# A change to a kernel

A Trainium2 kernel in raw Bass for eight cores. Each change is traced through the code before it is run; then its result is given, and at the end why.

## The inputs

From the reference program:

~~~python
kernel_name = 'mk_sandwich_d1_jaxref_1024_7cdbbc'
def setup_inputs(seed: int = 0):
    np.random.seed(seed)
    _w = jnp.asarray
    def _L0_attn_setup():
        import jax, jax.numpy as jnp
        import numpy as np
        KERNEL_SIZE = 16
        def _pad_amounts(kernel_size):
            side = (kernel_size - 1) // 2
            if (kernel_size - 1) % 2:
                return (side, side + 1)
            return (side, side)
        key = jax.random.key(seed)
        k1, k2, k3, k4 = jax.random.split(key, 4)
        B, T, H = (4, 2048, 1024)
        inputs = jax.random.normal(k1, (B, T, H), dtype=jnp.float32)
        w1 = jax.random.normal(k2, (H, H), dtype=jnp.float32) / np.sqrt(H)
        w2 = jax.random.normal(k3, (H, H), dtype=jnp.float32) / np.sqrt(H)
        v = jax.random.normal(k4, (H, 1), dtype=jnp.float32) / np.sqrt(H)
        return {'inputs': inputs, 'w1': w1, 'w2': w2, 'v': v}
    _L0_attn_in = _L0_attn_setup()
    def _L0_ffn_setup():
        import jax, jax.numpy as jnp
        import numpy as np
        H = 1024
        E = 8
        K = 2
        I = 1408
        B, S = (2, 1024)
        def _moe_forward(x, w_router, wg, wu, wd, wg_s, wu_s, wd_s):
            b, s, h = x.shape
            xf = x.reshape(-1, h)
            scores = jax.nn.softmax(xf @ w_router.T, axis=-1)
            topk_w, topk_idx = jax.lax.top_k(scores, K)
            topk_w = topk_w / (topk_w.sum(axis=-1, keepdims=True) + 1e-20)
            cw = (jax.nn.one_hot(topk_idx, E, dtype=xf.dtype) * topk_w[..., None]).sum(axis=1)
            g = jnp.einsum('th,ehi->tei', xf, wg)
            u = jnp.einsum('th,ehi->tei', xf, wu)
            eo = jnp.einsum('tei,eih->teh', jax.nn.silu(g) * u, wd)
            y = jnp.einsum('te,teh->th', cw, eo)
            y = y + jax.nn.silu(xf @ wg_s) * (xf @ wu_s) @ wd_s
            return y.reshape(b, s, h)
        key = jax.random.key(seed)
        ks = jax.random.split(key, 8)
        sc = 0.02
        return {'x': jax.random.normal(ks[0], (B, S, H), dtype=jnp.float32), 'w_router': jax.random.normal(ks[1], (E, H), dtype=jnp.float32) * sc, 'wg': jax.random.normal(ks[2], (E, H, I), dtype=jnp.float32) * sc, 'wu': jax.random.normal(ks[3], (E, H, I), dtype=jnp.float32) * sc, 'wd': jax.random.normal(ks[4], (E, I, H), dtype=jnp.float32) * sc, 'wg_s': jax.random.normal(ks[5], (H, I), dtype=jnp.float32) * sc, 'wu_s': jax.random.normal(ks[6], (H, I), dtype=jnp.float32) * sc, 'wd_s': jax.random.normal(ks[7], (I, H), dtype=jnp.float32) * sc}
    _L0_ffn_in = _L0_ffn_setup()
    _d = {
        "L0_attn_inputs": _L0_attn_in["inputs"],
        "L0_attn_w1": _L0_attn_in["w1"],
        "L0_attn_w2": _L0_attn_in["w2"],
        "L0_attn_v": _L0_attn_in["v"],
        "L0_ffn_w_router": _L0_ffn_in["w_router"],
        "L0_ffn_wg": _L0_ffn_in["wg"],
        "L0_ffn_wu": _L0_ffn_in["wu"],
        "L0_ffn_wd": _L0_ffn_in["wd"],
        "L0_ffn_wg_s": _L0_ffn_in["wg_s"],
        "L0_ffn_wu_s": _L0_ffn_in["wu_s"],
        "L0_ffn_wd_s": _L0_ffn_in["wd_s"],
    }
    _x0 = _d["L0_attn_inputs"]
    _d["L0_attn_inputs"] = jax.random.normal(jax.random.fold_in(jax.random.key(seed), 1), (8, 2048, 1024), dtype=_x0.dtype)
    del _x0
    return _d
~~~

## The kernel

This version passes the check below. Parts that the changes do not touch are left out, as marked.

~~~python
import numpy as np
from contextlib import ExitStack
import concourse.bass as bass
import concourse.mybir as mybir
from concourse.alu_op_type import AluOpType as A
from concourse.bass_utils import run_bass_kernel_spmd
F32 = mybir.dt.float32
BF16 = mybir.dt.bfloat16
F16 = mybir.dt.float16
U32 = mybir.dt.uint32
AX = mybir.AxisListType.X
AF = mybir.ActivationFunctionType
EPS = 1e-5
KW = 16
T, H, I, E = 2048, 1024, 1408, 8
TT = T // 128
HC = H // 128
IC = I // 128
NSP = T // 512
NJ = (2 * T - 1) // 128 + E
# ... lines 21 to 33 left out
M0 = 8
M1 = M0 + NJ
XR = 6
FORDER = [0, 1, 2, 3, 8, 9, 10, 11, 4, 5, 6, 7, 12, 13, 14, 15]
FGROUPS = [(0, 4), (4, 8), (8, 12), (12, 15), (15, 16)]
C_P, C_M, C_LE, C_J, C_E, C_R, C_BASE, C_T, C_BIT, NCST = 0, 1, 17, 81, 120, 128, 136, 144, 160, 168
HG = [(0, 512), (512, 512)]
GW = 4
NARG = 3
XW, PW = 640, 544
NX0 = 9
# ... lines 45 to 50 stand in the diff
    "t_win", "t_q", "t_p", "v_arg", "s_tanh", "t_sc", "v_scf", "t_sct", "v_sct",
    "v_nmx", "s_exp", "v_ub", "t_utr", "v_wtb", "t_band", "v_bev", "s_z", "v_x2", "st_x2",
    "cv_0", "cv_1", "cv_2", "cv_3", "cv_4", "cv_5",
# ... lines 54 to 56 left out
    "v_var3", "s_sqrt3", "v_aff3", "s_xm", "t_xt", "v_xe", "t_lg", "v_lgm", "s_rexp", "v_oh",
    "t_rk", "v_pos", "st_xm0", "st_xm1", "st_xm2", "st_xm3", "st_xm4", "st_xm5", "v_tab", "v_xs0", "ld_iota", "v_ohc", "t_lst", "v_lst", "t_sel", "v_idx",
# ... lines 59 to 68 left out
    for _ in range(n):
        next(gen, None)
def build_program():
# ... lines 72 to 76 left out
    d_wrt = nc.dram_tensor("wrt", [H, E], F32, kind="ExternalInput").ap()
# ... lines 78 to 80 left out
    d_iota = nc.dram_tensor("iota", [128, 128], F32, kind="ExternalInput").ap()
# ... lines 82 to 89 left out
    d_xm = nc.dram_tensor("xm_d", [T, H], BF16, kind="Internal").ap()
    d_ysh = nc.dram_tensor("ysh_d", [M0 * 128, H], F32, kind="Internal").ap()
    d_eo = nc.dram_tensor("eo_d", [NJ * 128, H], F32, kind="Internal").ap()
    with ExitStack() as ctx:
        en = ctx.enter_context
        S = {n: en(nc.semaphore(n)) for n in SEMS}
        idf = en(nc.sbuf_tensor("idf", [128, 128], F32))
        idb = en(nc.sbuf_tensor("idb", [128, 128], BF16))
        trib = en(nc.sbuf_tensor("trib", [128, 128], BF16))
        cst = en(nc.sbuf_tensor("cst_s", [128, NCST], F32))
        onesb = en(nc.sbuf_tensor("onesb", [128, 128], BF16))
        wrt = en(nc.sbuf_tensor("wrtb", [128, HC * E], BF16))
        stat = {k: en(nc.sbuf_tensor("st_" + k, [128, TT], F32))
# ... lines 103 to 107 left out
        with ExitStack() as actx:
            aen = actx.enter_context
            x2 = aen(nc.sbuf_tensor("x2", [128, TT * H], F32))
# ... lines 111 to 148 left out
        ohr = [at(XM0 + 6144 + i * 256, f"ohr{i}", [128, 128], F16) for i in range(4)]
# ... lines 150 to 153 left out
        xmfm = [en(nc.sbuf_tensor(f"xmfm{g}", [128, HC * 512], BF16)) for g in range(NSP)]
        hsh = en(nc.sbuf_tensor("hsh", [128, IC * 512], BF16))
        xm = [en(nc.sbuf_tensor(f"xm{i}", [128, H], BF16)) for i in range(XR)]
        yo = [en(nc.sbuf_tensor(f"yo{i}", [128, H], F32)) for i in range(2)]
        sg = [en(nc.sbuf_tensor(f"sg{i}", [128, 512], BF16)) for i in range(2)]
        fin = {k: en(nc.sbuf_tensor("fin_" + k, [128, TT], F32)) for k in ["m", "r", "a"]}
        fagg = en(nc.sbuf_tensor("fagg", [128, 2], F32))
        cnt = en(nc.sbuf_tensor("cnt", [128, E], F32))
        oh = [en(nc.sbuf_tensor(f"oh{k}", [128, TT * E], F32)) for k in range(2)]
        wk = [en(nc.sbuf_tensor(f"wk{k}", [128, TT], F32)) for k in range(2)]
        posf = [en(nc.sbuf_tensor(f"posf{k}", [128, TT], F32)) for k in range(2)]
        sloti = [en(nc.sbuf_tensor(f"sloti{k}", [128, TT], U32)) for k in range(2)]
        idxx = en(nc.sbuf_tensor("idxx", [128, NJ], U32))
        idxw = en(nc.sbuf_tensor("idxw", [128, NJ], U32))
# ... lines 168 to 178 stand in the diff
        pg = [en(nc.psum_tensor(f"pg{i}", [128, 512], F32)) for i in range(2)]
        pu = [en(nc.psum_tensor(f"pu{i}", [128, 512], F32)) for i in range(2)]
        po = [en(nc.psum_tensor(f"po{i}", [128, 512], F32)) for i in range(2)]
        ptx = en(nc.psum_tensor("ptx", [128, 1024], BF16))
        pth = en(nc.psum_tensor("pth", [128, 512], F32))
        pthb = pth[:, 0:512].bitcast(BF16)
# ... lines 185 to 190 left out
        xm_tp = d_xm.rearrange("(tt p) h -> p tt h", p=128)
# ... lines 192 to 223 left out
        def sync_program(e):
# ... lines 225 to 229 left out
            def store_weights(row, q, sem):
                e.dma_start(out=d_wb[q][row * 128:(row + 1) * 128, :],
                            in_=wbuf[1][:, PBASE[q]:PBASE[q] + PIECE[q]]).then_inc(S[f"{sem}{q}"], 16)
            for tau in range(TT):
                e.wait_ge(S["v_x2"], tau + 1)
                e.dma_start(out=x2_tp[:, tau, :], in_=x2[:, tau * H:(tau + 1) * H]).then_inc(
                    S["st_x2"], 16)
            attention_over(e)
            e.wait_ge(S["s_z"], TT)
            e.dma_start(out=iota[:], in_=d_iota).then_inc(S["ld_iota"], 16)
            for q in range(NP):
# ... lines 241 to 247 stand in the diff
                dst = ysh_tp[:, m, :] if m < M0 else eo_tp[:, block_of(m - M0), :]
                e.dma_start(out=dst, in_=yo[m % 2][:]).then_inc(S[f"st_y{m % 2}"], 16)
# ... lines 250 to 279 left out
        def gpsimd_program(e):
            e.dma_start(out=idb[:], in_=d_id).then_inc(S["ld_const"], 16)
            e.dma_start(out=onesb[:], in_=d_ones).then_inc(S["ld_const"], 16)
            e.dma_start(out=trib[:], in_=d_tri).then_inc(S["ld_const"], 16)
# ... lines 284 to 286 left out
            e.dma_start(out=wrt[:], in_=d_wrt.rearrange("(c p) j -> p c j", p=128)).then_inc(
# ... lines 288 to 297 left out
            def cast_in(b, row, q, sem):
# ... lines 299 to 316 left out
            def load(s, q):
                b, i = buf_of(s), s // 2
                n = 2 * i if i <= 3 else NCAST + 1
                if q == 0 and s % 2 == 0 and i <= 3:
                    for row in (n - 2, n - 1):
                        e.wait_ge(S[f"cv_{row}"], 16 * NP)
                if s == 3:
                    e.wait_ge(S[f"st_l{q}"], 16)
                e.indirect_dma_start(
# ... lines 326 to 329 left out
                    bounds_check=bc_w[n], oob_is_err=False).then_inc(S[f"lw{q}_{b}"], 16)
# ... lines 331 to 334 left out
            e.wait_ge(S["s_xm"], TT)
            e.wait_ge(S["st_x2"], 16 * TT)
            for q in range(NP):
                cast_in(0, R_FIRST, q, f"ld_e{q}")
            e.wait_ge(S["t_u"], IC)
            for i in range(3):
                r = e.memset(xs[i][:], 0.0)
            r.then_inc(S["v_xs0"], 1)
            for q in range(3):
                e.wait_ge(S["t_u"], (IC + 4, IC + 8, N0)[q])
# ... lines 345 to 348 left out
            for i in range(XR):
                e.wait_ge(S[f"st_xm{i}"], 16 * xm_uses(i))
            for j in range(3):
                gather(j)
            e.wait_ge(S["t_o"], 2 * M0)
# ... lines 354 to 356 left out
            for s in range(NJ):
# ... lines 358 to 361 left out
                for q in (0, 1, 3, 2):
                    if q == 3:
                        if s and next_of(s - 1) is not None:
                            e.wait_ge(S["t_o"], 2 * (M0 + s))
# ... lines 366 to 373 left out
                if s == NJ - 2:
                    e.wait_ge(S["t_o"], 2 * (M0 + s))
# ... lines 376 to 388 left out
        def tensor_program(e):
# ... lines 390 to 423 left out
            def score(sp, i):
# ... lines 425 to 434 left out
                r.then_inc(S["t_sc"], 1)
            def turn_scores(sp):
                e.wait_ge(S["v_scf"], sp + 1)
                e.wait_ge(S["v_p"], HC * min(sp + 2, NSP))
# ... lines 439 to 503 left out
            def wait_po(m, hh):
                if 1 <= m <= M1:
# ... lines 506 to 553 stand in the diff
                for ic in range(IC):
                    n = n0 + ic
# ... lines 556 to 560 left out
                    for k in range(HC):
                        o = PBASE[q] + k * w + c0
                        r = e.matmul(pg[n % 2][:, 0:512], wb[:, o:o + 128],
                                     xmfm[g][:, k * 512:(k + 1) * 512],
# ... lines 565 to 573 left out
                    step(slots)
                ld(3)
                e.wait_ge(S["v_h"], n0 + IC)
                for j in range(4):
                    for hh in range(2):
                        wait_po(m0 + j, hh)
                        for ic in range(IC):
                            r = e.matmul(po[hh][:, 0:512],
                                         hsh[:, ic * 512 + j * 128: ic * 512 + (j + 1) * 128],
                                         wb[:, DBASE + ic * H + hh * 512: DBASE + ic * H + hh * 512 + 512],
# ... lines 584 to 592 stand in the diff
                pass
            def wait_w(j, q):
                if j == 0:
                    e.wait_ge(S[f"ld_e{q}"], 16)
                elif j < NJ - 1:
                    e.wait_ge(S[f"lw{q}_{j % 2}"], 16 * ((j + 1) // 2))
# ... lines 599 to 628 left out
            def down(j):
                wait_w(j, 3)
                e.wait_ge(S["v_ht"], 3 * j + 3)
                for hh in range(2):
                    wait_po(M0 + j, hh)
# ... lines 634 to 638 left out
            def x_transpose(j):
# ... lines 640 to 642 left out
                else:
                    e.wait_ge(S["v_xe"], TT)
# ... lines 645 to 667 left out
        def scalar_program(e):
            n_sqrt = 0
            def sqrt(ap):
# ... lines 671 to 673 left out
                e.activation(ap, ap, AF.Sqrt).then_inc(S["s_sqrt"], 1)
            def norm1(tau):
                e.wait_ge(S["v_aff"], 1 if tau < NX0 else 2)
                e.activation(xn[:, tau * H:(tau + 1) * H], x2[:, tau * H:(tau + 1) * H],
                             AF.Identity, bias=stat["a1"][:, tau:tau + 1],
                             scale=stat["r1"][:, tau:tau + 1]).then_inc(S["s_xn"], 1)
            def query(sp, c):
                n = sp * HC + c
                e.wait_ge(S["t_q"], n + 1)
                e.activation(qw[sp % 2][:, c * 512:(c + 1) * 512], pq[0][:, 0:512],
                             AF.Identity).then_inc(S["s_q"], 1)
# ... lines 685 to 690 left out
            def norm2(tau):
                e.wait_ge(S["v_aff"], 3 + tau // 4)
                z = bbuf[:, (tau % 4) * H:(tau % 4 + 1) * H]
                e.activation(z, z, AF.Identity, bias=stat["a2"][:, tau:tau + 1],
                             scale=stat["r2"][:, tau:tau + 1]).then_inc(S["s_z"], 1)
# ... lines 696 to 700 left out
            for sp in range(NSP):
                for i in range(NQ):
# ... lines 703 to 705 left out
                    if sp == 0:
                        if i == 17:
                            sqrt(stat["r1"][:, NX0:TT])
                        if 18 <= i < 18 + TT - NX0:
                            norm1(NX0 + i - 18)
                    else:
                        if i == 4:
                            weights(sp - 1)
                        if i == 21:
                            sqrt(stat["r2"][:, sp * 4 - 4:sp * 4])
                        if 25 <= i <= 28:
# ... lines 717 to 751 stand in the diff
                    e.wait_ge(S["v_h"], n - 1)
                e.activation(sg[n % 2][:, 0:w], pg[n % 2][:, 0:w], AF.Silu).then_inc(S["s_silu"], 1)
            def evict(m):
                if m >= 2:
                    e.wait_ge(S[f"st_y{m % 2}"], 16 * (m // 2))
                for hh in range(2):
# ... lines 758 to 766 stand in the diff
                    step(slots)
                for j in range(4):
                    evict(4 * g + j)
                    step(slots)
            for _ in slots:
                pass
            for j in range(NJ):
                silu(N0 + 3 * j, CH[0][1])
                silu(N0 + 3 * j + 1, CH[1][1])
                if j:
                    evict(M0 + j - 1)
                silu(N0 + 3 * j + 2, CH[2][1])
            evict(M0 + NJ - 1)
            def last_root(f):
                for n, (lo, hi) in enumerate(FGROUPS):
                    if f == hi - 1:
                        e.wait_ge(S["v_varf"], f + 1)
                        e.activation(fin["r"][:, lo:hi], fin["r"][:, lo:hi], AF.Sqrt).then_inc(
                            S["s_sqrtf"], 1)
            def last_norm(f):
                e.wait_ge(S["v_afff"], group_of(f) + 1)
                e.activation(yb[f % 8][:], yb[f % 8][:], AF.Identity, bias=fin["a"][:, f:f + 1],
                             scale=fin["r"][:, f:f + 1]).then_inc(S["s_norm"], 1)
# ... lines 790 to 805 left out
        def vector_program(e):
            n_var = 0
            def ln_stats(srcs, mkey, vkey, tau):
                for ci, src in enumerate(srcs):
                    e.bn_stats(bnb[:, ci * 6:(ci + 1) * 6], src)
                e.drain()
                e.bn_aggr(agg[:], bnb[:, 0:12])
                e.drain()
                e.tensor_copy(stat[mkey][:, tau:tau + 1], agg[:, 0:1])
                e.tensor_copy(stat[vkey][:, tau:tau + 1], agg[:, 1:2])
                e.drain()
            def variance(k, lo, hi):
                nonlocal n_var
                n_var += 1
                e.tensor_scalar(stat["r" + k][:, lo:hi], stat["v" + k][:, lo:hi], EPS, None,
                                op0=A.add).then_inc(S["v_var"], 1)
            def affine(k, lo, hi, n):
# ... lines 823 to 826 left out
                e.scalar_tensor_tensor(stat["a" + k][:, lo:hi], stat["m" + k][:, lo:hi], -1.0, rr,
                                       op0=A.mult, op1=A.mult).then_inc(S["v_aff"], 1)
                e.drain()
            def x2_halves(tau):
                return [x2[:, tau * H + s0: tau * H + s0 + wd] for s0, wd in HG]
# ... lines 832 to 853 left out
            def add(sp, i):
# ... lines 855 to 857 left out
                if n >= NARG:
                    e.wait_ge(S["t_sc"], n - NARG + 1)
# ... lines 860 to 862 left out
                e.tensor_tensor(arg[n % NARG].rearrange("p (c t) -> p c t", t=512),
                                pjw3[sp % 2][:, cs, 9 + k:521 + k], qw3[sp % 2][:, cs, :],
                                op=A.add).then_inc(S["v_arg"], 1)
            def take_scores(sp):
                e.wait_ge(S["t_sc"], (sp + 1) * NQ)
# ... lines 868 to 871 left out
            def maxima(sp):
# ... lines 873 to 879 left out
                e.tensor_scalar(smx[:, 4:8], smx[:, 0:4], -1.0, None, op0=A.mult).then_inc(
# ... lines 881 to 899 left out
            def spread(g):
                if g >= 2:
                    e.wait_ge(S["t_utr"], g - 1)
                e.tensor_tensor(uw[g % 2][:, 121:265].rearrange("p (a k) -> p a k", k=KW),
                                rot[0][:, g % 4, 0:KW].unsqueeze(1).to_broadcast([128, 9, KW]),
                                band[:].rearrange("p (a k) -> p a k", k=KW),
                                op=A.mult).then_inc(S["v_ub"], 1)
# ... lines 907 to 918 left out
            def residual(tau):
                e.wait_ge(S["s_z"], tau + 1)
                e.tensor_tensor(x2[:, tau * H:(tau + 1) * H], x2[:, tau * H:(tau + 1) * H],
                                bbuf[:, (tau % 4) * H:(tau % 4 + 1) * H], op=A.add).then_inc(
# ... lines 923 to 937 left out
            for sp in range(NSP):
                for i in range(NQ):
# ... lines 940 to 972 left out
                    if sp + 1 < NSP:
                        if 11 <= i <= 29 and i % 3 == 2:
# ... lines 975 to 980 stand in the diff
            spread(TT - 4)
            for g in range(TT - 4, TT):
# ... lines 983 to 1072 stand in the diff
                    e.tensor_scalar(row, pf, 1.0 / 128, 127.0 / 256, op0=A.mult, op1=A.subtract)
                    e.drain()
                    e.tensor_scalar(row, row, 12582912.0, None, op0=A.add)
                    e.drain()
                    e.tensor_scalar(row, row, 12582912.0, None, op0=A.subtract)
# ... lines 1078 to 1091 stand in the diff
                row, b = tj[:, 2 * NJ:3 * NJ], tj[:, 3 * NJ:4 * NJ]
                e.tensor_scalar(sel[:], row, cst[:, C_P:C_P + 1], None, op0=A.is_equal)
                e.wait_ge(S["t_lst"], 2 * TT)
                e.tensor_copy(lst[:], pth[:, 0:128]).then_inc(S["v_lst"], 1)
                e.drain()
                e.wait_ge(S["t_sel"], 1)
                e.tensor_scalar(b, pth[:, 0:NJ], 0.0, BIG, op0=A.is_equal, op1=A.mult)
                e.drain()
                e.scalar_tensor_tensor(idxx[:], pth[:, 0:NJ], -1.0, b, op0=A.add, op1=A.add).then_inc(
                    S["v_idx"], 1)
                e.drain()
            def tables():
                c, en_, st = te[:, 0:8], te[:, 8:16], te[:, 16:24]
                o3 = tb.rearrange("p (j b) -> p j b", b=E)
                t3 = tb[:, 0:128].rearrange("p (b m) -> p b m", m=16)
# ... lines 1107 to 1113 left out
                t3 = tb[:, 0:64].rearrange("p (b m) -> p b m", m=E)
# ... lines 1115 to 1128 left out
                row, ij = tj[:, 2 * NJ:3 * NJ], tj[:, 3 * NJ:4 * NJ]
# ... lines 1130 to 1161 left out
                e.tensor_scalar(dl, st, 128.0, None, op0=A.mult)
                e.drain()
                e.tensor_tensor(dl, dl, cv(C_BASE, E), op=A.subtract)
                e.drain()
                s3 = tb[:, 0:128].rearrange("p (a b) -> p a b", b=E)
                for k in range(2):
                    e.tensor_tensor(s3, oh[k].rearrange("p (a b) -> p a b", b=E),
                                    dl.unsqueeze(1).to_broadcast([128, TT, E]), op=A.mult)
                    e.drain()
                    e.reduce_sum(tj[:, 0:TT], s3, axis=AX)
                    e.drain()
# ... lines 1173 to 1212 stand in the diff
                e.wait_ge(S["t_u"], n + 1)
                e.tensor_tensor(dst, sg[n % 2][:, 0:w], pu[n % 2][:, 0:w], op=A.mult).then_inc(
                    S["v_h"], 1)
            def h_evict(j, ch):
# ... lines 1217 to 1219 left out
                if ch == 0:
                    e.wait_ge(S["t_o"], 2 * (M0 + j - 1))
                e.tensor_copy(hT[j % 2][:, c0:c0 + w],
                              pthb[:, 0:w]).then_inc(S["v_ht"], 1)
            def x_evict(j):
                e.wait_ge(S["t_xs"], j + 1)
# ... lines 1226 to 1235 stand in the diff
                for ic in range(IC):
                    hidden(g * IC + ic, 512, hsh_at(ic))
                    step(slots)
                for j in range(4):
                    step(slots)
            for _ in slots:
                pass
            x_evict(0)
            for j in range(NJ):
                for ch in range(3):
                    c0, w = CH[ch]
                    if j == 0 and ch == 0:
                        e.wait_ge(S["t_o"], 2 * M0)
# ... lines 1249 to 1258 left out
            def last_mix(f):
# ... lines 1260 to 1277 left out
                e.scalar_tensor_tensor(y[:], b[:], w1, y[:], op0=A.mult, op1=A.add).then_inc(
# ... lines 1279 to 1286 left out
                e.tensor_scalar(fin["r"][:, f:f + 1], fagg[:, 1:2], EPS, None, op0=A.add).then_inc(
                    S["v_varf"], 1)
                e.drain()
            def last_affine(n):
                lo, hi = FGROUPS[n]
# ... lines 1292 to 1295 left out
                e.scalar_tensor_tensor(aa, fin["m"][:, lo:hi], -1.0, rr, op0=A.mult,
                                       op1=A.mult).then_inc(S["v_afff"], 1)
                e.drain()
            def last_add(f):
                e.wait_ge(S["s_norm"], f + 1)
                e.wait_ge(S[f"ld_f{f % 6}"], 16 * (f // 6 + 1))
                e.tensor_tensor(yb[f % 8][:], yb[f % 8][:], x2t[f % 6][:], op=A.add).then_inc(
# ... lines 1303 to 1363 left out
def make_inputs(x_b, w1, w2, v, w_router, pieces):
# ... lines 1365 to 1367 left out
    m = {
# ... lines 1369 to 1374 left out
        "iota": np.tile(np.arange(128, dtype=np.float32), (128, 1)),
# ... lines 1376 to 1400 left out
~~~

## The check

Each version is built for the chip and then run in the instruction-level simulator with its race detector on. The run must end, and the outputs must be finite and agree with the reference within bounds. A version can fail by a data race, a semaphore race, a deadlock, NaN or inf, wrong values, a read of memory that it has not written, or a refusal by the build. The simulator fills memory that was never written with NaN and refuses most reads of bytes that still belong to an earlier tile. The race detector takes semaphore waits and drains, with what follows from them, as order. Queue order serves between TensorE's matmuls and transposes, except in the row-tile case below; on another engine it does not order a compute instruction's write after an earlier compute instruction's read, whatever the distance. It also counts as data races, when nothing orders them, two engines on one PSUM bank and 32-partition quadrant, reads included; two matmuls from different row tiles of one tiling mode into one bank and quadrant; and two Pool instructions in which different Q7 cores both read or both write the same 16 partitions, the cores being counted from each operand's start partition. A wait on an engine's compute instruction covers its earlier compute instructions. Most reads of SBUF or PSUM bytes last written under another tensor's name are refused, padding included.

## Change 1, to the kernel above

~~~diff
--- before.py
+++ after.py
@@ -45,6 +45,13 @@
 WINS = [5, 9, 13, 16]
 NCONST = 6
 NQ = KW * (HC // GW)
+STAT_AT = {k: (6 + k,) for k in range(10)}
+ROOT_AT = {1: 1, 5: 2, 9: 3}
+XM_AT = {3: (4, 5), 4: (6, 7), 7: (8, 9), 8: (10, 11), 11: (12, 13), 12: (14, 15)}
+K_LOGITS, K_SOFT, K_FIRST, K_SECOND, K_WEIGHT, K_PLACE, K_TAB, K_PICK = 14, 14, 15, 16, 17, 18, 21, 28
+PAIR_AT = {19: range(0, 4), 20: range(4, 8), 23: range(8, 12), 24: range(12, 16),
+           25: range(16, 20), 26: range(20, 26), 27: range(26, 32)}
+NSLOT = 2 * (IC + 4)
 SEMS = [
     "ld_x0", "ld_x1", "ld_x2", "ld_x3", "ld_idf", "ld_cst", "ld_const", "ld_w",
     "v_var", "s_sqrt", "v_aff", "s_xn", "v_warm", "v_win", "s_q", "v_p",
@@ -168,11 +175,12 @@
         iota = en(nc.sbuf_tensor("iota_s", [128, 128], F32))
         rowf = [en(nc.sbuf_tensor(f"rowf{k}", [128, TT], F32)) for k in range(2)]
         colf = [en(nc.sbuf_tensor(f"colf{k}", [128, TT], F32)) for k in range(2)]
-        ohc = [en(nc.sbuf_tensor(f"ohc{i}", [128, 128], F16)) for i in range(4)]
+        ohca = en(nc.sbuf_tensor("ohca", [128, 512], F16))
+        ohc = [ohca[:, i * 128:(i + 1) * 128] for i in range(4)]
+        pre = [ohca[:, i * 192:(i + 1) * 192].bitcast(BF16) for i in range(2)]
         lst = en(nc.sbuf_tensor("lst", [128, 128], F16))
         sel = en(nc.sbuf_tensor("sel", [128, NJ], F16))
-        mb = en(nc.sbuf_tensor("mb", [128, 4 * E], BF16))
-        rt = en(nc.sbuf_tensor("rt", [128, 224], F32))
+        rt = en(nc.sbuf_tensor("rt", [128, 352], F32))
         tb = en(nc.sbuf_tensor("tb", [128, NJ * E], F32))
         tj = en(nc.sbuf_tensor("tj", [128, 4 * NJ], F32))
         te = en(nc.sbuf_tensor("te", [128, 64], F32))
@@ -241,7 +249,7 @@
                 e.wait_ge(S[f"ld_s{q}"], 16)
                 store_weights(R_SHARED, q, "st_s")
             for m in range(M1):
-                for q in {M0: (0, 1, 2), M0 + 1: (3,)}.get(m, ()):
+                for q in {M0 - 1: (0,), M0: (1, 2), M0 + 1: (3,)}.get(m, ()):
                     e.wait_ge(S[f"lw{q}_1"], 16)
                     store_weights(R_LAST, q, "st_l")
                 e.wait_ge(S["s_y"], 2 * (m + 1))
@@ -506,48 +514,49 @@
                     e.wait_ge(S["s_y"], 2 * (m - 1) + hh + 1)
                 elif m > M1:
                     e.wait_ge(S["v_po"], m - M1)
-            def router(lo, hi):
-                for sp in range(lo, hi):
-                    yield
-                    for tau in range(sp * 4, sp * 4 + 4):
-                        bank = ptx if tau % 2 == 0 else pthb
-                        e.wait_ge(S["s_xm"], tau + 1)
-                        if tau >= 2:
-                            e.wait_ge(S["v_xe"], tau - 1)
-                        if sp:
-                            e.wait_ge(S["v_pos"], sp)
-                        for c in range(HC):
-                            r = e.transpose(bank[:, c * 128:(c + 1) * 128],
-                                            xm[tau % XR][:, c * 128:(c + 1) * 128], idb[:])
-                        r.then_inc(S["t_xt"], 1)
-                        if tau % 2:
-                            yield
-                    e.wait_ge(S["v_xe"], sp * 4 + 4)
-                    for j in range(4):
-                        for k in range(HC):
-                            r = e.matmul(pth[:, j * E:(j + 1) * E],
-                                         xmfm[sp][:, k * 512 + j * 128: k * 512 + (j + 1) * 128],
-                                         wrt[:, k * E:(k + 1) * E], start=(k == 0), stop=(k == HC - 1))
-                    r.then_inc(S["t_lg"], 1)
-                    yield
-                    yield
-                    e.wait_ge(S["v_oh"], sp + 1)
-                    e.matmul(pth[:, 64:96], trib[:], mb[:], start=True, stop=True)
-                    e.matmul(pth[:, 96:128], onesb[:], mb[:], start=True, stop=True).then_inc(
-                        S["t_rk"], 1)
-                    yield
-                if hi == NSP:
-                    yield
-                    e.wait_ge(S["v_pos"], NSP)
-                    for n in range(2 * TT):
-                        e.wait_ge(S["v_ohc"], n + 1)
-                        e.matmul(pth[:, 0:128], ohr[n % 4][:], ohc[n % 4][:], start=(n == 0),
-                                 stop=(n == 2 * TT - 1)).then_inc(S["t_lst"], 1)
-                        if n % 4 == 3:
-                            yield
-                    e.wait_ge(S["v_lst"], 1)
-                    e.matmul(pth[:, 0:NJ], lst[:], sel[:], start=True, stop=True).then_inc(
-                        S["t_sel"], 1)
+            def xm_transpose(tau):
+                bank = ptx if tau % 2 == 0 else pthb
+                e.wait_ge(S["s_xm"], tau + 1)
+                if tau >= 2:
+                    e.wait_ge(S["v_xe"], tau - 1)
+                for c in range(HC):
+                    r = e.transpose(bank[:, c * 128:(c + 1) * 128],
+                                    xm[tau % XR][:, c * 128:(c + 1) * 128], idb[:])
+                r.then_inc(S["t_xt"], 1)
+            def logits():
+                e.wait_ge(S["v_xe"], TT)
+                for tau in range(TT):
+                    for k in range(HC):
+                        o = k * 512 + tau % 4 * 128
+                        r = e.matmul(pth[:, tau * E:(tau + 1) * E], xmfm[tau // 4][:, o:o + 128],
+                                     wrt[:, k * E:(k + 1) * E], start=(k == 0), stop=(k == HC - 1))
+                r.then_inc(S["t_lg"], 1)
+            def ranks():
+                e.wait_ge(S["v_oh"], 1)
+                e.matmul(pth[:, 128:256], trib[:], pre[1][:, 64:192], start=True, stop=False)
+                e.matmul(pth[:, 128:256], onesb[:], pre[0][:, 56:184], start=False, stop=True)
+                e.matmul(pth[:, 256:264], onesb[:], pre[0][:, 184:192], start=True, stop=True).then_inc(
+                    S["t_rk"], 1)
+            def pair(n):
+                e.wait_ge(S["v_pos"], 1)
+                e.wait_ge(S["v_ohc"], n + 1)
+                e.matmul(pth[:, 0:128], ohr[n % 4][:], ohc[n % 4], start=(n == 0),
+                         stop=(n == 2 * TT - 1)).then_inc(S["t_lst"], 1)
+            def pick():
+                e.wait_ge(S["v_lst"], 1)
+                e.matmul(pth[:, 0:NJ], lst[:], sel[:], start=True, stop=True).then_inc(S["t_sel"], 1)
+            def router():
+                for k in range(NSLOT):
+                    for tau in XM_AT.get(k - 1, ()):
+                        xm_transpose(tau)
+                    if k == K_LOGITS:
+                        logits()
+                    if k == K_WEIGHT:
+                        ranks()
+                    for n in PAIR_AT.get(k - 1, ()):
+                        pair(n)
+                    if k == K_PICK + 1:
+                        pick()
                     yield
             def shared(g, n0, m0, b, ld, slots):
                 wb = wbuf[b]
@@ -584,9 +593,10 @@
                                          start=(ic == 0), stop=(ic == IC - 1))
                         r.then_inc(S["t_o"], 1)
                     step(slots)
-            for _ in router(0, 1):
-                pass
-            slots = router(1, NSP)
+            for tau in range(4):
+                xm_transpose(tau)
+            slots = router()
+            e.wait_ge(S["v_xe"], 4)
             shared(0, 0, 0, 1, lambda q: e.wait_ge(S[f"ld_s{q}"], 16), slots)
             shared(1, IC, 4, 1, lambda q: None, slots)
             for _ in slots:
@@ -717,35 +727,40 @@
                             norm2(sp * 4 - 4 + i - 25)
                     if sp + 1 < NSP and 9 <= i <= 30 and i % 3 == 0:
                         query(sp + 1, (i - 9) // 3)
+            def root3(sp):
+                r3 = stat["r3"][:, sp * 4:sp * 4 + 4]
+                e.wait_ge(S["v_var3"], sp + 1)
+                e.activation(r3, r3, AF.Sqrt).then_inc(S["s_sqrt3"], 1)
+            def norm3(tau):
+                e.wait_ge(S["v_aff3"], tau // 4 + 1)
+                if tau >= XR:
+                    e.wait_ge(S[f"st_xm{tau % XR}"], 16 * (tau // XR))
+                    e.wait_ge(S["t_xt"], tau - XR + 1)
+                e.activation(xm[tau % XR][:], x2[:, tau * H:(tau + 1) * H], AF.Identity,
+                             bias=stat["a3"][:, tau:tau + 1],
+                             scale=stat["r3"][:, tau:tau + 1]).then_inc(S["s_xm"], 1)
+                e.wait_ge(S["s_xm"], tau + 1)
+                e.dma_start(out=xm_tp[:, tau, :], in_=xm[tau % XR][:]).then_inc(
+                    S[f"st_xm{tau % XR}"], 16)
+            def router():
+                for k in range(NSLOT):
+                    if k - 1 in ROOT_AT:
+                        root3(ROOT_AT[k - 1])
+                    for tau in XM_AT.get(k, ()):
+                        norm3(tau)
+                    if k == K_SOFT + 1:
+                        e.wait_ge(S["v_lgm"], 1)
+                        e.activation(rt[:, 0:128], rt[:, 0:128], AF.Exp).then_inc(S["s_rexp"], 1)
+                    yield
             weights(NSP - 1)
+            root3(0)
             sqrt(stat["r2"][:, TT - 4:TT])
             for tau in range(TT - 4, TT):
                 norm2(tau)
+            e.wait_ge(S["t_sc"], NSP * NQ)
+            for tau in range(4):
+                norm3(tau)
             attention_over(e)
-            def router(lo, hi):
-                for sp in range(lo, hi):
-                    r3 = stat["r3"][:, sp * 4:sp * 4 + 4]
-                    e.wait_ge(S["v_var3"], sp + 1)
-                    e.activation(r3, r3, AF.Sqrt).then_inc(S["s_sqrt3"], 1)
-                    e.wait_ge(S["v_aff3"], sp + 1)
-                    for tau in range(sp * 4, sp * 4 + 4):
-                        if tau >= XR:
-                            e.wait_ge(S[f"st_xm{tau % XR}"], 16 * (tau // XR))
-                            e.wait_ge(S["t_xt"], tau - XR + 1)
-                        e.activation(xm[tau % XR][:], x2[:, tau * H:(tau + 1) * H], AF.Identity,
-                                     bias=stat["a3"][:, tau:tau + 1],
-                                     scale=stat["r3"][:, tau:tau + 1]).then_inc(S["s_xm"], 1)
-                        e.wait_ge(S["s_xm"], tau + 1)
-                        e.dma_start(out=xm_tp[:, tau, :], in_=xm[tau % XR][:]).then_inc(
-                            S[f"st_xm{tau % XR}"], 16)
-                        if tau % 2:
-                            yield
-                    yield
-                    e.wait_ge(S["v_lgm"], sp + 1)
-                    e.activation(rt[:, 32:64], rt[:, 0:32], AF.Exp).then_inc(S["s_rexp"], 1)
-                    yield
-                    yield
-                    yield
             def silu(n, w):
                 e.wait_ge(S["t_g"], n + 1)
                 if n >= 2:
@@ -758,9 +773,7 @@
                     e.wait_ge(S["t_o"], 2 * m + hh + 1)
                     e.activation(yo[m % 2][:, hh * 512:(hh + 1) * 512], po[hh][:, 0:512],
                                  AF.Identity).then_inc(S["s_y"], 1)
-            for _ in router(0, 1):
-                pass
-            slots = router(1, NSP)
+            slots = router()
             for g in range(2):
                 for ic in range(IC):
                     silu(g * IC + ic, 512)
@@ -975,6 +988,24 @@
                             project(sp + 1, (i - 11) // 3)
                         if i == NQ - 1:
                             project(sp + 1, HC - 1)
+            def stats3(tau):
+                ln_stats(x2_halves(tau), "m3", "v3", tau)
+            def variance3(sp):
+                e.tensor_scalar(stat["r3"][:, sp * 4:sp * 4 + 4], stat["v3"][:, sp * 4:sp * 4 + 4],
+                                EPS, None, op0=A.add).then_inc(S["v_var3"], 1)
+            def affine3(sp):
+                r3, a3 = stat["r3"][:, sp * 4:sp * 4 + 4], stat["a3"][:, sp * 4:sp * 4 + 4]
+                e.wait_ge(S["s_sqrt3"], sp + 1)
+                e.reciprocal(r3, r3)
+                e.drain()
+                e.scalar_tensor_tensor(a3, stat["m3"][:, sp * 4:sp * 4 + 4], -1.0, r3,
+                                       op0=A.mult, op1=A.mult).then_inc(S["v_aff3"], 1)
+            def take_xt(tau):
+                bank = ptx if tau % 2 == 0 else pthb
+                x3 = xmfm[tau // 4].rearrange("p (c t) -> p c t", t=512)
+                j = tau % 4
+                e.wait_ge(S["t_xt"], tau + 1)
+                e.tensor_copy(x3[:, :, j * 128:(j + 1) * 128], bank[:, 0:H]).then_inc(S["v_xe"], 1)
             take_scores(NSP - 1)
             maxima(NSP - 1)
             turn_weights(NSP - 1)
@@ -983,90 +1014,102 @@
                 take_band(g)
                 if g + 1 < TT:
                     spread(g + 1)
+                stats3(g - (TT - 4))
                 stats2(g)
+            variance3(0)
             variance("2", TT - 4, TT)
+            affine3(0)
             affine("2", TT - 4, TT, 2 + NSP)
             for tau in range(TT - 4, TT):
                 residual(tau)
             attention_over(e)
             e.wait_ge(S["s_z"], TT)
             e.wait_ge(S["ld_cst"], 16)
-            e.memset(cnt[:], 0.0)
             def cv(c, n):
                 return cst[:, c:c + n]
-            def stats3(sp):
-                lo = sp * 4
-                for tau in range(lo, lo + 4):
-                    ln_stats(x2_halves(tau), "m3", "v3", tau)
-                e.tensor_scalar(stat["r3"][:, lo:lo + 4], stat["v3"][:, lo:lo + 4], EPS, None,
-                                op0=A.add).then_inc(S["v_var3"], 1)
-            def best(p, k, sp):
-                m, o = rt[:, 160 + 4 * k:164 + 4 * k], oh[k][:, sp * 32:(sp + 1) * 32]
+            def best(p, k):
+                m = rt[:, 256 + 16 * k:272 + 16 * k]
                 p3 = p.rearrange("p (a b) -> p a b", b=E)
-                o3 = o.rearrange("p (a b) -> p a b", b=E)
-                t3 = rt[:, 64:96].rearrange("p (a b) -> p a b", b=E)
-                tm = rt[:, 168:172]
+                o3 = oh[k].rearrange("p (a b) -> p a b", b=E)
+                t3 = tb[:, 0:128].rearrange("p (a b) -> p a b", b=E)
+                tm = rt[:, 288:304]
                 e.reduce_max(m, p3, axis=AX)
                 e.drain()
-                e.tensor_tensor(t3, p3, m.unsqueeze(2).to_broadcast([128, 4, E]), op=A.is_equal)
-                e.drain()
-                e.tensor_tensor(t3, t3, cv(C_R, E).unsqueeze(1).to_broadcast([128, 4, E]), op=A.mult)
+                e.tensor_tensor(t3, p3, m.unsqueeze(2).to_broadcast([128, TT, E]), op=A.is_equal)
+                e.drain()
+                e.tensor_tensor(t3, t3, cv(C_R, E).unsqueeze(1).to_broadcast([128, TT, E]), op=A.mult)
                 e.drain()
                 e.reduce_max(tm, t3, axis=AX)
                 e.drain()
-                e.tensor_tensor(o3, t3, tm.unsqueeze(2).to_broadcast([128, 4, E]), op=A.is_equal)
-                e.drain()
-            def choose(sp):
-                lg3 = pth[:, 0:32].rearrange("p (a b) -> p a b", b=E)
-                l3 = rt[:, 0:32].rearrange("p (a b) -> p a b", b=E)
-                pr, pr3 = rt[:, 32:64], rt[:, 32:64].rearrange("p (a b) -> p a b", b=E)
-                mx, sm = rt[:, 172:176], rt[:, 176:180]
-                e.wait_ge(S["t_lg"], sp + 1)
+                e.tensor_tensor(o3, t3, tm.unsqueeze(2).to_broadcast([128, TT, E]), op=A.is_equal)
+                e.drain()
+            def soft():
+                lg3 = pth[:, 0:128].rearrange("p (a b) -> p a b", b=E)
+                l3 = rt[:, 0:128].rearrange("p (a b) -> p a b", b=E)
+                mx = rt[:, 304:320]
+                e.memset(pre[0][:, 0:64], 0.0)
+                e.memset(pre[1][:, 0:64], 0.0)
+                e.wait_ge(S["t_lg"], 1)
                 e.reduce_max(mx, lg3, axis=AX)
                 e.drain()
-                e.tensor_tensor(l3, lg3, mx.unsqueeze(2).to_broadcast([128, 4, E]),
+                e.tensor_tensor(l3, lg3, mx.unsqueeze(2).to_broadcast([128, TT, E]),
                                 op=A.subtract).then_inc(S["v_lgm"], 1)
-                e.wait_ge(S["s_rexp"], sp + 1)
+            def first():
+                pr3 = rt[:, 0:128].rearrange("p (a b) -> p a b", b=E)
+                sm = rt[:, 320:336]
+                e.wait_ge(S["s_rexp"], 1)
                 e.reduce_sum(sm, pr3, axis=AX)
                 e.drain()
                 e.reciprocal(sm, sm)
                 e.drain()
-                e.tensor_tensor(pr3, pr3, sm.unsqueeze(2).to_broadcast([128, 4, E]), op=A.mult)
-                e.drain()
-                best(pr, 0, sp)
-                e.scalar_tensor_tensor(rt[:, 96:128], oh[0][:, sp * 32:(sp + 1) * 32], -2.0, pr,
+                e.tensor_tensor(pr3, pr3, sm.unsqueeze(2).to_broadcast([128, TT, E]), op=A.mult)
+                e.drain()
+                best(rt[:, 0:128], 0)
+            def second():
+                e.scalar_tensor_tensor(rt[:, 128:256], oh[0][:], -2.0, rt[:, 0:128],
                                        op0=A.mult, op1=A.add)
                 e.drain()
-                best(rt[:, 96:128], 1, sp)
-                e.tensor_tensor(mb[:], oh[0][:, sp * 32:(sp + 1) * 32],
-                                oh[1][:, sp * 32:(sp + 1) * 32], op=A.add).then_inc(S["v_oh"], 1)
-                ws = rt[:, 180:184]
-                e.tensor_tensor(ws, rt[:, 160:164], rt[:, 164:168], op=A.add)
+                best(rt[:, 128:256], 1)
+                e.tensor_tensor(tb[:, 0:128], oh[0][:], oh[1][:], op=A.add)
+                e.tensor_tensor(pre[1][:, 64:192], oh[0][:], oh[1][:], op=A.add)
+                e.drain()
+                e.tensor_copy(pre[0][:, 64:72], tb[:, 0:8])
+                e.tensor_tensor(pre[0][:, 72:192], tb[:, 8:128], tb[:, 0:120], op=A.add)
+                e.drain()
+                e.tensor_copy(tb[:, 128:144], pre[0][:, 64:80])
+                e.tensor_tensor(tb[:, 144:256], pre[0][:, 80:192], pre[0][:, 64:176], op=A.add)
+                e.drain()
+                e.tensor_copy(tb[:, 0:32], tb[:, 128:160])
+                e.tensor_tensor(tb[:, 32:128], tb[:, 160:256], tb[:, 128:224], op=A.add)
+                e.drain()
+                e.tensor_copy(pre[0][:, 64:128], tb[:, 0:64])
+                e.tensor_tensor(pre[0][:, 128:192], tb[:, 64:128], tb[:, 0:64], op=A.add).then_inc(
+                    S["v_oh"], 1)
+                e.drain()
+            def shares():
+                ws = rt[:, 336:352]
+                e.tensor_tensor(ws, rt[:, 256:272], rt[:, 272:288], op=A.add)
                 e.drain()
                 e.tensor_scalar(ws, ws, 1e-20, None, op0=A.add)
                 e.drain()
                 e.reciprocal(ws, ws)
                 e.drain()
                 for k in range(2):
-                    e.tensor_tensor(wk[k][:, sp * 4:sp * 4 + 4], rt[:, 160 + 4 * k:164 + 4 * k], ws,
-                                    op=A.mult)
-                e.drain()
-            def place(sp):
-                e.wait_ge(S["t_rk"], sp + 1)
-                for j in range(4):
-                    e.tensor_tensor(rt[:, 128 + j * E:136 + j * E], pth[:, 64 + j * E:72 + j * E],
-                                    cnt[:], op=A.add)
-                    e.drain()
-                    e.tensor_tensor(cnt[:], cnt[:], pth[:, 96 + j * E:104 + j * E], op=A.add)
-                    e.drain()
-                rk3 = rt[:, 128:160].rearrange("p (a b) -> p a b", b=E)
-                t3 = rt[:, 64:96].rearrange("p (a b) -> p a b", b=E)
-                e.tensor_tensor(rk3, rk3, cv(C_BASE, E).unsqueeze(1).to_broadcast([128, 4, E]), op=A.add)
+                    e.tensor_tensor(wk[k][:], rt[:, 256 + 16 * k:272 + 16 * k], ws, op=A.mult)
+                e.drain()
+            def place():
+                rk = tb[:, 128:256]
+                rk3 = rk.rearrange("p (a b) -> p a b", b=E)
+                t3 = tb[:, 0:128].rearrange("p (a b) -> p a b", b=E)
+                e.wait_ge(S["t_rk"], 1)
+                e.tensor_copy(cnt[:], pth[:, 256:264])
+                e.tensor_tensor(rk3, pth[:, 128:256].rearrange("p (a b) -> p a b", b=E),
+                                cv(C_BASE, E).unsqueeze(1).to_broadcast([128, TT, E]),
+                                op=A.add).then_inc(S["v_pos"], 1)
                 e.drain()
                 for k in range(2):
-                    pf, col, row = [t[k][:, sp * 4:sp * 4 + 4] for t in (posf, colf, rowf)]
-                    e.tensor_tensor(rt[:, 64:96], oh[k][:, sp * 32:(sp + 1) * 32], rt[:, 128:160],
-                                    op=A.mult)
+                    pf, col, row = posf[k][:], colf[k][:], rowf[k][:]
+                    e.tensor_tensor(tb[:, 0:128], oh[k][:], rk, op=A.mult)
                     e.drain()
                     e.reduce_sum(pf, t3, axis=AX)
                     e.drain()
@@ -1078,14 +1121,12 @@
                     e.drain()
                     e.scalar_tensor_tensor(col, row, -128.0, pf, op0=A.mult, op1=A.add)
                     e.drain()
-                e.tensor_copy(rt[:, 192:196], rt[:, 128:132]).then_inc(S["v_pos"], 1)
-                e.drain()
             def pair(n):
                 tau, k = divmod(n, 2)
                 if n >= 4:
                     e.wait_ge(S["t_lst"], n - 3)
                 e.tensor_scalar(ohr[n % 4][:], iota[:], rowf[k][:, tau:tau + 1], None, op0=A.is_equal)
-                e.tensor_scalar(ohc[n % 4][:], iota[:], colf[k][:, tau:tau + 1],
+                e.tensor_scalar(ohc[n % 4], iota[:], colf[k][:, tau:tau + 1],
                                 cst[:, C_T + tau:C_T + tau + 1], op0=A.is_equal, op1=A.mult).then_inc(
                     S["v_ohc"], 1)
             def pick():
@@ -1173,40 +1214,33 @@
                     r = e.tensor_tensor(sloti[k][:], posf[k][:], tj[:, 0:TT], op=A.add)
                     e.drain()
                 r.then_inc(S["v_tab"], 1)
-            def router(lo, hi):
-                for sp in range(lo, hi):
-                    r3, a3 = stat["r3"][:, sp * 4:sp * 4 + 4], stat["a3"][:, sp * 4:sp * 4 + 4]
-                    e.wait_ge(S["s_sqrt3"], sp + 1)
-                    e.reciprocal(r3, r3)
-                    e.drain()
-                    e.scalar_tensor_tensor(a3, stat["m3"][:, sp * 4:sp * 4 + 4], -1.0, r3,
-                                           op0=A.mult, op1=A.mult).then_inc(S["v_aff3"], 1)
-                    yield
-                    x3 = xmfm[sp].rearrange("p (c t) -> p c t", t=512)
-                    for tau in range(sp * 4, sp * 4 + 4):
-                        bank = ptx if tau % 2 == 0 else pthb
-                        j = tau % 4
-                        e.wait_ge(S["t_xt"], tau + 1)
-                        e.tensor_copy(x3[:, :, j * 128:(j + 1) * 128], bank[:, 0:H]).then_inc(
-                            S["v_xe"], 1)
-                        if tau % 2:
-                            yield
-                    choose(sp)
-                    yield
-                    if sp + 1 < NSP:
-                        stats3(sp + 1)
-                    yield
-                    place(sp)
-                    yield
-                if hi == NSP:
-                    e.wait_ge(S["ld_iota"], 16)
-                    tables()
-                    yield
-                    for n in range(2 * TT):
+            def router():
+                for k in range(NSLOT):
+                    if k - 1 in ROOT_AT:
+                        affine3(ROOT_AT[k - 1])
+                    for tau in STAT_AT.get(k, ()):
+                        stats3(tau)
+                    if k in ROOT_AT:
+                        variance3(ROOT_AT[k])
+                    for tau in XM_AT.get(k - 1, ()):
+                        take_xt(tau)
+                    if k == K_SOFT:
+                        soft()
+                    if k == K_FIRST:
+                        first()
+                    if k == K_SECOND:
+                        second()
+                    if k == K_WEIGHT:
+                        shares()
+                    if k == K_PLACE:
+                        place()
+                    if k == K_TAB:
+                        e.wait_ge(S["ld_iota"], 16)
+                        tables()
+                    for n in PAIR_AT.get(k, ()):
                         pair(n)
-                        if n % 4 == 3:
-                            yield
-                    pick()
+                    if k == K_PICK:
+                        pick()
                     yield
             def hidden(n, w, dst):
                 e.wait_ge(S["s_silu"], n + 1)
@@ -1226,10 +1260,13 @@
                 e.tensor_copy(xT[j % 2][:], ptx[:, 0:H]).then_inc(S["v_xt"], 1)
             def hsh_at(ic):
                 return hsh[:, ic * 512:(ic + 1) * 512]
-            stats3(0)
-            for _ in router(0, 1):
-                pass
-            slots = router(1, NSP)
+            stats3(4)
+            take_xt(0)
+            take_xt(1)
+            stats3(5)
+            take_xt(2)
+            take_xt(3)
+            slots = router()
             for g in range(2):
                 if g:
                     e.wait_ge(S["t_o"], 8 * g)
~~~

### Trace

1. Hunks in order.
- Tables STAT_AT, ROOT_AT, XM_AT, K_*, PAIR_AT; NSLOT = 2*(11+4) = 30.
- `ohca` [128,512] F16 holds `ohc` (4 x 128) and `pre` (2 x 192 as BF16); `mb` goes; `rt` grows to 352.
- Sync: the R_LAST store of q 0 moves to m = 7.
- TensorE: slot-driven `xm_transpose`, one `logits` over 16 tiles, one `ranks`, `pair`, `pick`; banks ptx and pth.
- ScalarE: `root3`, `norm3`; tiles 0-3 run before `attention_over`; one Exp of 128 columns.
- VectorE: stats3(0..3) in the band loop, variance3/affine3(0) early; batched soft/first/second/shares/place; `pair` without `[:]`; a new router with `wait_ge(S["ld_iota"], 16)` under K_TAB.

2. Does early normalisation hang? VectorE incs `v_var3` to 1 after the band loop. ScalarE `root3(0)` waits for 1 and incs `s_sqrt3`; `affine3(0)` waits for that before `affine("2")`. VectorE's `variance("2")` comes before that wait, so no cycle forms. x2 tiles 0-3 reach ScalarE through `v_aff3` >= 1, which follows stats3 on VectorE. stats3 shares bnb and agg with stats2, but `ln_stats` drains after each stage. No hang.

3. May `norm3(0..3)` write xm before `attention_over`? xm is allocated after the attention stack, and its overlays are in lines left out. The added wait is `t_sc` >= 4*32 = 128. Which buffers lie there is not printed, so this stays open and no verdict is taken from it.

4. Slots for the x path. Stats: tau 4 and 5 come before the slots, 6 at slot 0, 7 at slot 1, then variance3(1) at slot 1; root3(1) and affine3(1) at slot 2; norm3(4,5) at slot 3; transposes and takes at slot 4. Middle: stats 8-11 at slots 2-5, variance3(2) at 5, norm3(8,9) at 7, transposes at 8. Last: stats 12-15 at slots 6-9, norm3(14,15) at 12, transposes at 13, logits at 14. norm3(12) needs `t_xt` 7, met by tau 6 at slot 5. Transpose 15 needs `v_xe` 14, met by take 13 at slot 12. Each wait points to an earlier slot, or to an earlier operation in its own slot.

5. PSUM bank pth. `logits` waits `v_xe` >= 16, so takes from pthb are over. `soft` reads 0:128 after `t_lg`. `ranks` waits `v_oh`, incremented by VectorE after that read. `place` waits `t_rk`; its second PSUM read carries `v_pos`, and TensorE `pair` waits `v_pos` >= 1. The accumulation groups run one after another, so a start clears only bits of finished groups; the Trainium skill's PSUM page says data are kept. The bank is ordered throughout.

6. Is the prefix right? s0 = oh0+oh1 in tb[0:128] and pre[1][64:192]. Shift 8: pre[0][72:192] = tb[8:128]+tb[0:120]. Shift 16: tb[144:256] = pre[0][80:192]+pre[0][64:176]. Shift 32: tb[32:128] = tb[160:256]+tb[128:224]. Shift 64: pre[0][128:192] = tb[64:128]+tb[0:64]. Drains separate them; counts reach at most 16, exact in BF16. The matmul reads pre[0][56:184]: columns 56:64 are zero from the memset, then the inclusive sums of the tile before. Columns 184:192 give the totals for cnt. tb has 312 columns and needs 256. The ranks agree with the old running count.

7. rt fields: 0:128, 128:256, 256:272, 272:288, 288:304, 304:320, 320:336, 336:352; disjoint. Reuse of ohca: `pair(0)` writes ohc[0] after `place` waited `t_rk` 1, so the ranks matmuls have read pre. Same tensor name. Closed by that wait.

8. Sync at m = 7: `lw0_1` >= 16 comes from Pool after `t_u` and Pool's earlier waits, none of which needs a store at m >= 7. No cycle.

9. Is everything `pair` reads ready at slot 19? It reads `iota[:]`, rowf, colf and cst. rowf and colf come from `place` at slot 18, with drains. `iota` is filled by sync: `e.dma_start(out=iota[:], in_=d_iota).then_inc(S["ld_iota"], 16)`, issued after `s_z` >= 16. Before the change the router did `e.wait_ge(S["ld_iota"], 16)`, then tables, then all pairs. After it the wait stands under `if k == K_TAB`, slot 21. PAIR_AT puts pairs 0-3 at slot 19 and 4-7 at slot 20.

10. Does another chain order that DMA before slot 19? From its `s_z` wait on, VectorE's waits up to there are `s_z`, `ld_cst`, `s_sqrt3`, `t_xt`, `t_lg`, `s_rexp`, `t_rk`, `s_silu`, `t_u` and `t_o`. `s_z` precedes the issue of the DMA and says nothing of its completion. No printed TensorE, ScalarE or Pool line waits on `ld_iota`. Sync's later waits on `ld_s` and `lw` belong to other DMAs, and the Trainium skill's DMA page says that only the full 16 of a semaphore count, not a partial one, means all data landed, and that DMAs on one queue are not ordered. So at n = 0, `e.tensor_scalar(ohr[n % 4][:], iota[:], ...)` reads bytes that nothing orders after the DMA write. In time the 64 KiB transfer should be long finished, so the values would be right, but the detector counts order, not time.

11. The rest: `tables` at 21 still follows its wait, and pairs 8-31 and pick follow that. TensorE's pairs run one slot later; `t_lst` >= n-3 for pair 4 at slot 20 is met by TensorE's slot 20 without needing pair 4 first. No hang.

12. Weighing: arithmetic, banks and slot waits hold. The certain fault is iota read by pairs 0-7 with its load wait two slots too late. The xm overlay is possible only and would be the same kind of failure. The forecast is that the race detector reports VectorE's read of iota against the sync DMA's write.

Verdict before the run: it fails with a data race (chance of passing: 5 in 100).

### Result

The version read memory that it had not written, or went out of bounds.

~~~text
RuntimeError: Attempt to read data for sbuf tensor xmfm0 (id: 128) accessed memory that's potentially conflicting with
  - xs0 (line 145, 
~~~

## Trying a fix

The message, cut after "line 145,", says that a read of `xmfm0` (id 128) met bytes last written under the name `xs0`, whose own line number is 145. So `xs0` overlays part of `xmfm0`. The only printed write of `xs0` before the gathers is Pool's `e.memset(xs[i][:], 0.0)`, released by `t_u` >= IC = 11. That count once marked the last read of `xmfm0`, since the logits of tiles 0-3 came before `shared(0, ...)`. The change's batched `logits()` reads `xmfm[0]` at slot 14, after group 0's slots 0-10 beside the 11 gate/up steps and 11-13 beside the outputs. The memset can therefore run first. Pool can wait for `t_lg` 1, carried by the last logits matmul; moving the batched `logits()` ahead of `t_u` 11 is impossible with these slots, as it needs `v_xe` 16. The same kind of slip, a wait left behind its reader, is the `ld_iota` wait of steps 9 and 10; it moves to `K_PLACE`.

~~~diff
--- before.py
+++ after.py
@@ -345,5 +345,5 @@
             for q in range(NP):
                 cast_in(0, R_FIRST, q, f"ld_e{q}")
-            e.wait_ge(S["t_u"], IC)
+            e.wait_ge(S["t_lg"], 1)
             for i in range(3):
                 r = e.memset(xs[i][:], 0.0)
@@ -1234,7 +1234,7 @@
                         shares()
                     if k == K_PLACE:
+                        e.wait_ge(S["ld_iota"], 16)
                         place()
                     if k == K_TAB:
-                        e.wait_ge(S["ld_iota"], 16)
                         tables()
                     for n in PAIR_AT.get(k, ()):
~~~

`t_lg` 1 follows every read of `xmfm0`, group 0's matmuls included, so the memset comes after them. The wait closes no printed cycle: Pool's next weight loads need `t_u` 15, which TensorE reaches only after slot 14. `ld_iota` needs `s_z` 16 and now precedes `pair(0)`. The remaining risk is another overlay in left-out lines, chiefly under the early `xm` writes, or a race reported later. A pass is more likely than not. Chance of passing: 73 in 100.

The patched version passed the check.

The run confirms that the fault of the message is gone; the patched version was not run on a chip. The `t_lg` wait cures it and gives up the memset's overlap with group 0's last output matmuls and the logits. Pool's memset could instead stand behind its `t_u` >= IC + 4 wait. The `ld_iota` wait did stand behind its readers, but the message does not name `iota`.

## Why change 1 failed

The deciding rule is the check's: most reads of bytes last written under another tensor's name are refused. The overlay's address is not printed; the message alone shows the shared bytes. Before the change, the logits of tiles 0-3 ran in `router(0, 1)`, ahead of `shared(0, ...)`, so the later `t_u` 11 on TensorE covered them too.

A chip would be harmed too (not run): engines are ordered only by semaphores, so logits of the first tiles could be taken from zeros and tokens routed wrongly.

The trace in hindsight. No step visited the lifetime of `xmfm[0]`. Step 5 followed the moved `logits` only through PSUM, and step 8 touched Pool's waits only for a cycle.

The race on `iota` that step 12 forecast is not what the run reported. Step 10 misses a chain, so the "certain fault" of step 12 does not follow. At g = 1, before slot 15, VectorE waits `t_o` >= 8; the last of those matmuls waited `s_y` >= 6; `evict(2)` had waited `st_y0` >= 16. That store follows the iota load on the sync queue. By the Trainium skill's DMA page a semaphore increment lands after all earlier writes of its SDMA engine, and both copies span 128 partitions, so likely all 16 engines. On a chip that likely orders the load before `pair(0)` at slot 19. The failing run reported only `xmfm0`, and the patched version also has the earlier `ld_iota` wait.

To carry over. When a change moves a read of a buffer later, find every wait that released that buffer's bytes for reuse, under any overlaid name, and check that its count still comes after the moved read.
